# A change to a kernel

A Trainium2 kernel in raw Bass. Each change is traced through the code before it is run; then its result is given, and at the end why.

## The inputs

From the reference program:

~~~python
kernel_name = 'mk_cond_resid_d4_seqx_r4_45e015'
~~~

The reference program's inputs, by name, type and shape:

~~~text
x: float32 [2, 1024, 256]
cond_1024: float32 [2, 256]
L0_cond_W_q: float32 [256, 256]
L0_cond_b_q: float32 [256]
L0_cond_W_kv: float32 [256, 512]
L0_cond_b_kv: float32 [512]
L0_cond_no_op_k: float32 [1, 16, 1, 16]
L0_cond_no_op_v: float32 [1, 16, 1, 16]
L0_cond_W_proj: float32 [256, 256]
L0_cond_b_proj: float32 [256]
L1_cond_router_w: float32 [8, 256]
L1_cond_router_t_w: float32 [8, 256]
L1_cond_router_bias: float32 [8]
L1_cond_sw1: float32 [512, 256]
L1_cond_sw3: float32 [512, 256]
L1_cond_sw2: float32 [256, 512]
L1_cond_rw1: float32 [8, 128, 256]
L1_cond_rw2: float32 [8, 256, 128]
L2_cond_weight_matrix: float32 [512, 256]
L2_cond_W_proj: float32 [256, 256]
L2_cond_b_proj: float32 [256]
L3_cond_Wx: float32 [256, 1024]
L3_cond_Wh: float32 [256, 1024]
L3_cond_b: float32 [1024]
~~~

## The kernel

This version passes the check below. Parts that the changes do not touch are left out, as marked.

~~~python
from contextlib import ExitStack
import concourse.bass as bass
from concourse import mybir
F32 = mybir.dt.float32
ALU = mybir.AluOpType
ACT = mybir.ActivationFunctionType
AX = mybir.AxisListType
PE_ENGINE = mybir.EngineType.PE
P = 128
B, T, D = 2, 1024, 256
C = D // P
HEADS = 16
HS = 512
E = 8
G4 = 4 * D
TOP_K = 2
EPS = 1e-9
U = 8
NB = U * B
BATCHES = T // U
LEAD = 3
READY = 2 * U
J = 4
HC = D // J
GI, GF, GO, GC = 0, 1, 2, 3
UNITS = 3
KS = P // 32
BLOCKS = UNITS * KS
FOLD = (0, 1, 2, 3, 4)
FOLD_1, FOLD_2 = 3, 7
SMALL = {}
def _pack_small():
    at = 0
    for name, width in (("cond", C * B), ("b_q", C), ("b_kv", 2 * C), ("no_k", C), ("no_v", C),
                        ("b_proj2", C), ("router", C * E), ("router_t", C * E), ("router_bias", E),
                        ("head", C * HEADS), ("before", E * E), ("ident", P), ("own", NB), ("pick", P),
                        ("sum_tiles", NB), ("mine", 2 * E), ("b_proj", D)):
        SMALL[name] = (at, at + width)
        at += width
    return at
N_SMALL = _pack_small()
def cond_stack_kernel(nc, x, small, wkv, wq, wproj, up, we, down, wproj2, wu, wx, wh, bias_z, y):
    ctx = ExitStack()
    with ctx:
        def sb(name, shape):
            return ctx.enter_context(nc.sbuf_tensor(name, shape, F32))
        def sem(name):
            return ctx.enter_context(nc.semaphore(name))
# ... lines 49 to 52 left out
        up_sb = sb("up_sb", [P, C, J, 4 * P])
        we_sb = sb("we_sb", [P, C, D])
# ... lines 55 to 60 left out
        def part(name, pattern=None, **kw):
            ap = small_sb[:, SMALL[name][0]:SMALL[name][1]]
            return ap.rearrange(pattern, **kw) if pattern else ap
# ... lines 64 to 72 left out
        before = part("before", "p (e f) -> p e f", e=E)
# ... lines 74 to 86 left out
        value_w = sb("value_w", [P, D])
# ... lines 88 to 91 left out
        down_e = sb("down_e", [P, BLOCKS, D])
# ... lines 93 to 97 left out
        x1_first = sb("x1_first", [P, C, J, 32])
        fall_both = sb("fall_both", [P, 2, E])
        w1 = sb("w1", [B * HEADS, NB])
        w1_own = sb("w1_own", [P, NB])
        x1 = sb("x1", [P, C, J, 32])
# ... lines 103 to 126 left out
        half_act = sb("half_act", [P, P])
# ... lines 128 to 131 left out
        hid_t = sb("hid_t", [P, BLOCKS * 32])
# ... lines 133 to 136 left out
        WIN = 2 * U
        h_ring = sb("h_ring", [P, U, C, WIN])
        NCELL = C * B
# ... lines 140 to 143 left out
        BANK = 512
        psum = ctx.enter_context(nc.psum_tensor("psum", [P, 8 * BANK], F32))
        bank = [psum[:, n * BANK:(n + 1) * BANK] for n in range(8)]
# ... lines 147 to 150 left out
        T_I, Z_C = 3 * BANK + HC, 4 * BANK
# ... lines 152 to 154 left out
        def by_row(ap):
            return ap.rearrange("p (c r) -> p c r", r=32)
# ... lines 157 to 161 left out
        cell_c = cell_all.rearrange("p (q k) -> p q k", k=4)[:, :, 3]
        units = bank[5]
        scores_b = bank[5][0:B * HEADS, 0:NB]
        route_b = bank[5][:, 32:32 + E]
        partial_b = bank[7][:, 0:D]
        x3_b = bank[7][:, D:D + C * NB].rearrange("p (c t) -> p c t", c=C)
        attn_b = bank[7][:, D + C * NB:D + 2 * C * NB].rearrange("p (c t) -> p c t", c=C)
        scores_first_b = bank[6][0:B * HEADS, 64:64 + LEAD * NB]
        attn_first_b = bank[6][:, 128:128 + 2 * C * NB].rearrange("p (c n t) -> p c n t", c=C, n=2)
# ... lines 171 to 198 left out
        xa_in = sem("xa_in")
        x_ready = sem("x_ready")
        first_scores = sem("first_scores")
        first_w1 = sem("first_w1")
        w1_out = sem("w1_out")
        own_first = sem("own_first")
        own_out = sem("own_out")
        attn_made = sem("attn_made")
        x1_out = sem("x1_out")
# ... lines 208 to 210 left out
        ratio_out = sem("ratio_out")
        s_in = sem("s_in")
        s_out = sem("s_out")
        inv_in = sem("inv_in")
        inv_out = sem("inv_out")
        stream_made = sem("stream_made")
        gate_step = sem("gate_step")
        gates_out = sem("gates_out")
        up_made = sem("up_made")
        gelu_out = sem("gelu_out")
        hid_a_out = sem("hid_a_out")
        hid_s_out = sem("hid_s_out")
        hid_e_out = sem("hid_e_out")
        hid_st = sem("hid_st")
        hid_e0t = sem("hid_e0t")
        hid_e1t = sem("hid_e1t")
        down_made = sem("down_made")
        partial_out = sem("partial_out")
        x3_made = sem("x3_made")
        x3_out = sem("x3_out")
        moved = sem("moved")
        bias_scaled = sem("bias_scaled")
        x_bias = sem("x_bias")
        f_based = sem("f_based")
        i_based = sem("i_based")
        x_injected = sem("x_injected")
# ... lines 237 to 253 left out
        def _(sp):
            sp.dma_start(small_sb[:, :], small).then_inc(small_in, 16)
            sp.dma_start(wkv_sb[:], wkv).then_inc(w_in["wkv"], 16)
            sp.dma_start(wq_sb[:], wq).then_inc(w_in["wq"], 16)
            sp.dma_start(x_first[:].rearrange("p n c t -> p n (c t)"),
                         x[0:LEAD].rearrange("n p k -> p n k")).then_inc(w_in["x_first"], 16)
            for name, dst, src in (("wproj", wproj_sb, wproj), ("we", we_sb, we), ("down", down_sb, down),
                                   ("up", up_sb, up), ("wproj2", wproj2_sb, wproj2), ("wu", wu_sb, wu)):
                sp.dma_start(dst[:], src).then_inc(w_in[name], 16)
            sp.dma_start(bias_sb[:], bias_z).then_inc(w_in["bias_z"], 16)
            sp.dma_start(wx_sb[:], wx).then_inc(w_in["wx"], 16)
            sp.dma_start(wh_sb[:], wh).then_inc(w_in["wh"], 16)
            def load_a(n):
                sp.dma_start(x_a[:].rearrange("p c t -> p (c t)"), n).then_inc(xa_in, 16)
            def load_s(n):
                sp.dma_start(x_s[:].rearrange("p c t -> p (c t)"), n).then_inc(xs_in, 16)
            load_a(x[LEAD - 1])
            load_s(x[LEAD])
            sp.wait_ge(xa_in, 16)
            sp.wait_ge(xs_in, 16)
            sp.sem_inc(x_ready, READY + U)
            with sp.Fori(0, BATCHES) as i:
                sp.wait_ge(x1_out, i * U + (READY + U))
                load_a(x[bass.ds(i + LEAD, 1), :, :].rearrange("n p k -> p (n k)"))
                sp.wait_ge(route_made, i * U + (READY + U))
                load_s(x[bass.ds(i + (LEAD + 1), 1), :, :].rearrange("n p k -> p (n k)"))
                sp.wait_ge(xa_in, i * 16 + 32)
                sp.wait_ge(xs_in, i * 16 + 32)
                sp.sem_inc(x_ready, U)
                sp.wait_ge(y_made, i * U + U)
                sp.dma_start(y[bass.ds(i, 1), :, :].rearrange("n p k -> p (n k)"),
                             y_sb[:].rearrange("p c t -> p (c t)")).then_inc(y_stored, 16)
            sp.wait_ge(y_stored, 16 * (BATCHES + 1))
        @block.gpsimd
        def _(pool):
# ... lines 289 to 295 left out
            pool.sem_inc(h_read, READY + U)
            pool.memset(w1_own[:, :], 0.0).then_inc(cleared, 1)
            pool.memset(value_w[:, :], 0.0).then_inc(cleared, 1)
            pool.memset(own_both[:, :], 0.0).then_inc(cleared, 1)
            pool.memset(x1_first[:], 0.0).then_inc(cleared, 1)
            pool.memset(x1[:], 0.0).then_inc(cleared, 1)
            pool.memset(route_t[:, :], 0.0).then_inc(cleared, 1)
            pool.memset(h_ring[:, :, :, :], 0.0).then_inc(cleared, 1)
            pool.memset(one[:, :], 1.0).then_inc(cleared, 1)
            pool.memset(half[:, :], 0.5).then_inc(cleared, 1)
            pool.wait_ge(cleared, 9)
            pool.memset(w1_own[32:33, :], 1.0).then_inc(cleared, 1)
            pool.memset(own_both[32:33, :], 1.0).then_inc(cleared, 1)
            pool.wait_ge(cleared, 11)
            def add_eight(terms, out, at):
                pool.wait_ge(gate_step, at)
                pool.tensor_tensor(terms[:, :, 0:4], terms[:, :, 0:4], terms[:, :, 4:8], ALU.add).then_inc(gate_step, 1)
                pool.wait_ge(gate_step, at + 1)
                pool.tensor_tensor(terms[:, :, 0:2], terms[:, :, 0:2], terms[:, :, 2:4], ALU.add).then_inc(gate_step, 1)
                pool.wait_ge(gate_step, at + 2)
                pool.tensor_tensor(out, terms[:, :, 0:1], terms[:, :, 1:2], ALU.add).then_inc(gate_step, 1)
            def gates(count, u_tanh):
                rivals = sel[:, :].unsqueeze(1).to_broadcast([P, E, E])
                own_sel = sel[:, :].unsqueeze(2).to_broadcast([P, E, E])
                pool.sem_clear(gate_step)
                pool.wait_ge(fall_out, count)
                pool.tensor_tensor(num[:, :], one[:, :], u_tanh, ALU.add)
                pool.tensor_tensor(rest[:, :], one[:, :], u_tanh, ALU.subtract).then_inc(ratio_in, U)
                pool.wait_ge(ratio_out, count)
                pool.tensor_tensor(num[:, :], num[:, :], ratio[:, :], ALU.mult).then_inc(gate_step, 1)
                for k in range(4):
# ... lines 327 to 329 left out
                pool.tensor_tensor(rest[:, :], num[:, :], one[:, :], ALU.add).then_inc(s_in, U)
                pool.wait_ge(s_out, count)
                pool.tensor_tensor(sel[:, :], s_all[:, :], router_bias, ALU.add).then_inc(gate_step, 1)
                pool.wait_ge(gate_step, 6)
# ... lines 334 to 357 left out
                pool.tensor_tensor(comb_b[:, :], top[:, :], bad[:, :].to_broadcast([P, E]),
                                   ALU.mult).then_inc(gate_step, 1)
                pool.wait_ge(inv_out, count)
                pool.tensor_tensor(comb[:, :], s_top[:, :], inv[:, :].to_broadcast([P, E]),
                                   ALU.mult).then_inc(gate_step, 1)
# ... lines 363 to 368 left out
                pool.wait_ge(gate_step, 30)
            def weigh(count):
                pool.wait_ge(gelu_out, count)
                return pool.tensor_tensor(hid_e[:, :].rearrange("p (e n) -> p e n", e=2), gelu_act[:, :, :],
                                          gate_w[:, :].unsqueeze(2).to_broadcast([P, 2, P]), ALU.mult)
            def move():
                return pool.tensor_copy(x3[:, :, 0:NB], x3[:, :, NB:2 * NB])
            gates(U, fall_both[:, 0, :])
            weigh(U).then_inc(hid_e_out, U)
# ... lines 378 to 391 left out
                pool.tensor_tensor(y_sb[:, :, :], x3[:, :, 0:NB], half_h[:, :, :], ALU.add).then_inc(y_made, U)
                pool.wait_ge(y_made, i * U + U)
                move().then_inc(moved, U)
        @block.scalar
        def _(act):
            act.preload_act_table_set("gelu_and_others")
            def fall_tanh(count):
                act.wait_ge(route_made, count)
                nc.scalar.activation(fall[:, :], route_b, ACT.Tanh, scale=-1.0 / 32).then_inc(fall_out, U)
            def unit_acts(count):
                act.wait_ge(up_made, count)
                nc.scalar.activation(half_act[:, :], units[:, 0:P], ACT.Tanh, scale=0.5)
                nc.scalar.activation(gelu_act[:, :, :].rearrange("p e n -> p (e n)"), units[:, 2 * P:4 * P],
                                     ACT.Gelu).then_inc(gelu_out, U)
            def take_partial(count, up_to):
                act.wait_ge(down_made, count)
                nc.scalar.activation(partial[:, :], partial_b, ACT.Copy).then_inc(partial_out, up_to)
            act.wait_ge(first_scores, 1)
            act.wait_ge(score_out, 2)
            nc.scalar.activation(w1_first[:, :], scores_first_b, ACT.Tanh, bias=score_b[:, 0:1],
                                 scale=0.5).then_inc(first_w1, 1)
            act.wait_ge(route_made, READY)
            nc.scalar.activation(fall_both[:, :, :], route_first_b, ACT.Tanh, scale=-1.0 / 32).then_inc(fall_out, READY)
            def take_fold(k):
                act.wait_ge(fold_made, k + 1)
                nc.scalar.activation(down_e[:, k, :], bank[FOLD[k % len(FOLD)]][:, 0:D], ACT.Copy,
                                     scale=(0.5 if k < KS else 1.0) / (1 + TOP_K)).then_inc(fold_out, 1)
            for k in range(FOLD_1):
                take_fold(k)
            unit_acts(U)
            act.wait_ge(u_in_out, 1)
            nc.scalar.activation(u_act[:, :, :], u_in[:, :, :], ACT.Gelu).then_inc(u_out, 1)
            for k in range(FOLD_1, BLOCKS):
                take_fold(k)
            act.wait_ge(hid_e_out, U)
            unit_acts(2 * U)
            take_partial(READY, READY)
            with act.Fori(READY, READY + T, U) as t:
                for u in range(U):
                    now = act.snap(t + (u + 1))
                    step = slice(u * B, (u + 1) * B)
                    act.wait_ge(f_turned, now)
                    nc.scalar.activation(f_act[:, :].rearrange("p (c b) -> p c b", b=B),
                                         by_row(t_f)[:, :, step], ACT.Tanh).then_inc(a_f, 1)
                    act.wait_ge(i_and_c_in, act.snap(t * 2 + (2 * u + 2)))
                    nc.scalar.activation(i_and_c_out.rearrange("p g (c b) -> p g c b", b=B),
                                         i_and_c[:, :, :, step], ACT.Tanh).then_inc(terms_in, 1)
                    act.wait_ge(o_made, now)
                    nc.scalar.activation(o_act[:, :].rearrange("p (c b) -> p c b", b=B),
                                         by_row(z_o)[:, :, step], ACT.Tanh)
                    act.wait_ge(cell, now)
                    nc.scalar.activation(c_tanh, cell_c, ACT.Tanh).then_inc(cell_tanh, 1)
                    if u == 2:
                        take_partial(now, U)
                    elif u == 1:
                        fall_tanh(now)
                        nc.scalar.activation(w1[:, :], scores_b, ACT.Tanh, bias=score_b[:, 0:1],
                                             scale=0.5).then_inc(w1_out, U)
                    elif u == 5:
                        unit_acts(now)
        @block.vector
        def _(dve):
            def pairs(ap):
                return ap.unsqueeze(2).to_broadcast([P, C, B])
            nc.vector.memset(partial_b, 0.0).then_inc(bank_clear, 1)
            nc.vector.memset(cell_all, 0.0).then_inc(bank_clear, 1)
            nc.vector.memset(addend[:, :], 1.0).then_inc(terms_set, 1)
            nc.vector.memset(o_act[:, :], 0.0).then_inc(terms_set, 1)
            dve.wait_ge(cleared, 11)
# ... lines 461 to 468 left out
            dve.wait_ge(diff_made, 2)
            for dst, src in ((k_heads, k_diff), (v_heads, v_diff)):
                for m in range(C):
                    nc.vector.tensor_tensor(dst[:, m, :, :],
                                            head[:, m, :].unsqueeze(1).to_broadcast([P, B, HEADS]),
                                            src[:, m, :].unsqueeze(2).to_broadcast([P, B, HEADS]),
                                            ALU.mult).then_inc(heads_made, 1)
            dve.wait_ge(score_made, 1)
            nc.vector.tensor_copy(score_w[:, :, :].rearrange("p c r -> p (c r)"),
                                  bank[1][:, 0:C * B * HEADS]).then_inc(score_out, 1)
            nc.vector.tensor_scalar(score_b[:, :], bank[2][0:B * HEADS, 0:1], 0.5, None,
                                    ALU.mult).then_inc(score_out, 1)
            def mask(src, done, up_to):
                nc.vector.scalar_tensor_tensor(out=w1_own[0:B * HEADS, :], in0=src, scalar=1.0, in1=own,
                                               op0=ALU.add, op1=ALU.mult).then_inc(done, up_to)
            def invert_ratio(count):
                dve.wait_ge(ratio_in, count)
                nc.vector.reciprocal(ratio[:, :], rest[:, :]).then_inc(ratio_out, U)
            def invert_s(count):
                dve.wait_ge(s_in, count)
                nc.vector.reciprocal(s_all[:, :], rest[:, :]).then_inc(s_out, U)
            def invert_inv(count):
                dve.wait_ge(inv_in, count)
                nc.vector.reciprocal(inv[:, :], den_eps[:, :]).then_inc(inv_out, U)
            def attended(dst, attn, src):
                nc.vector.tensor_tensor(dst[:, :, :, 0:NB], attn.unsqueeze(2).to_broadcast([P, C, J, NB]),
                                        src.unsqueeze(2).to_broadcast([P, C, J, NB]), ALU.add).then_inc(x1_out, U)
            def hidden_a(count):
                dve.wait_ge(gelu_out, count)
                nc.vector.scalar_tensor_tensor(out=hid_a[:, :], in0=half_act[:, :], scalar=1.0, in1=units[:, 0:P],
                                               op0=ALU.add, op1=ALU.mult).then_inc(hid_a_out, U)
            def hidden_s(count):
                dve.wait_ge(hid_a_out, count)
                nc.vector.tensor_tensor(hid_s[:, :], hid_a[:, :], units[:, P:2 * P], ALU.mult).then_inc(hid_s_out, U)
            def turn(unit, src, done, up_to):
                nc.vector.transpose(hid_t[:, unit * P:(unit + 1) * P], src).then_inc(done, up_to)
            def layer3(up_to):
                nc.vector.tensor_tensor(x3[:, :, NB:2 * NB].rearrange("p c (u b) -> p c u b", b=B),
                                        x3_b.rearrange("p c (u b) -> p c u b", b=B),
                                        cond_t[:, :, :].unsqueeze(2).to_broadcast([P, C, U, B]),
                                        ALU.add).then_inc(x3_out, up_to)
            def bias_x(up_to):
                nc.vector.tensor_copy(z_x, bias_sb[:, :, :]).then_inc(x_bias, up_to)
            def base_f(up_to):
                nc.vector.tensor_copy(z_f, z_x[:, GF, :]).then_inc(f_based, up_to)
            dve.wait_ge(w_in["we"], 16)
            for c in range(C):
                at = we_sb[:, c, c * P:(c + 1) * P]
                nc.vector.tensor_tensor(at, at, ident, ALU.add).then_inc(we_ident, 1)
            dve.wait_ge(value_made, 1)
            nc.vector.tensor_copy(value_w[0:B * HEADS, :], bank[3][0:B * HEADS, 0:D]).then_inc(value_out, 1)
            nc.vector.tensor_tensor(value_w[B * HEADS:B * HEADS + 1, :], bank[3][B * HEADS:B * HEADS + 1, 0:D],
                                    b_proj, ALU.add).then_inc(value_out, 1)
            dve.wait_ge(first_w1, 1)
# ... lines 523 to 526 left out
            mask(w1_first[:, 2 * NB:3 * NB], own_first, 1)
            dve.wait_ge(value_made, 2)
            nc.vector.tensor_copy(route_t[0:B, :], route_t_b).then_inc(value_out, 1)
            dve.wait_ge(w_in["x_first"], 16)
            dve.wait_ge(attn_made, 1)
            attended(x1_first, attn_first_b[:, :, 0, :], x_first[:, 0, :, :])
            attended(x1, attn_first_b[:, :, 1, :], x_first[:, 1, :, :])
            invert_ratio(U)
            invert_s(U)
            hidden_a(U)
            hidden_s(U)
            dve.wait_ge(hid_s_out, U)
            turn(0, hid_s[:, :], hid_st, READY)
            dve.wait_ge(u_made, 1)
            nc.vector.tensor_tensor(u_in[:, :, :], u_b, pairs(b_proj2), ALU.add).then_inc(u_in_out, 1)
            dve.wait_ge(w_in["bias_z"], 16)
            nc.vector.tensor_scalar(bias_sb[:, 0:GC, :], bias_sb[:, 0:GC, :], 0.5, None,
                                    ALU.mult).then_inc(bias_scaled, 1)
            dve.wait_ge(w_in["wx"], 16)
# ... lines 546 to 551 left out
            turn(1, hid_e[:, 0:P], hid_e0t, READY)
            turn(2, hid_e[:, P:2 * P], hid_e1t, READY)
            invert_ratio(2 * U)
            dve.wait_ge(w_in["wh"], 16)
            nc.vector.tensor_scalar(wh_sb[:, :, 0:GC * D], wh_sb[:, :, 0:GC * D], 0.25, None,
                                    ALU.mult).then_inc(wh_scaled, 1)
            nc.vector.tensor_scalar(wh_sb[:, :, GC * D:], wh_sb[:, :, GC * D:], 0.5, None,
                                    ALU.mult).then_inc(wh_scaled, 1)
            invert_s(2 * U)
            hidden_a(2 * U)
            hidden_s(2 * U)
            dve.wait_ge(fold_out, BLOCKS)
            dve.wait_ge(terms_set, 2)
            nc.vector.memset(factor, 0.0).then_inc(terms_set, 1)
            dve.wait_ge(terms_set, 3)
            nc.vector.memset(factor_q[:, :, 3], 0.5).then_inc(terms_set, 1)
            nc.vector.tensor_scalar(c_tanh.rearrange("p (c b) -> p c b", b=B), cond, 2.0, None,
                                    ALU.mult).then_inc(terms_set, 1)
            dve.wait_ge(bias_scaled, 1)
            bias_x(READY)
            dve.wait_ge(x3_made, READY)
            dve.wait_ge(cond_done, 1)
            layer3(READY)
            dve.wait_ge(hid_s_out, 2 * U)
            turn(0, hid_s[:, :], hid_st, U)
            invert_inv(2 * U)
# ... lines 578 to 580 left out
            def close(slot):
                nc.vector.scalar_tensor_tensor(out=h_ring[:, slot, :, WIN - B:WIN],
                                               in0=o_act[:, :].rearrange("p (c b) -> p c b", b=B), scalar=1.0,
                                               in1=c_tanh.rearrange("p (c b) -> p c b", b=B),
                                               op0=ALU.add, op1=ALU.mult).then_inc(hid, 1)
            with dve.Fori(READY, READY + T, U) as t:
                now = t
                for u in range(U):
# ... lines 589 to 593 left out
                    if u == 0:
                        nc.vector.tensor_copy(z_i, z_x[:, GI, :]).then_inc(i_based, U)
                        nc.vector.transpose(z_c, z_x[:, GC, :])
                        nc.vector.transpose(z_o, z_x[:, GO, :]).then_inc(x_turned, U)
                    elif u == 1:
                        dve.wait_ge(x_ready, now)
                        dve.wait_ge(stream_made, now)
                        attended(x1, attn_b, x_a[:, :, :])
                    elif u == 2:
                        turn(2, hid_e[:, P:2 * P], hid_e1t, U)
                    elif u == 3:
                        dve.wait_ge(w1_out, now)
                        mask(w1[:, :], own_out, U)
                    elif u == 4:
                        invert_s(now)
                        dve.wait_ge(x3_made, now)
                        dve.wait_ge(moved, now)
                        layer3(U)
                    elif u == 7:
                        hidden_s(now)
                        invert_inv(now)
                        dve.wait_ge(hid_s_out, now)
                        turn(0, hid_s[:, :], hid_st, U)
                    dve.wait_ge(f_made, now)
                    nc.vector.transpose(t_f, z_f).then_inc(f_turned, 1)
# ... lines 619 to 629 left out
                    if u == 1:
                        dve.wait_ge(hid_e_out, now)
                        turn(1, hid_e[:, 0:P], hid_e0t, U)
                    elif u == 2:
                        invert_ratio(now)
                    elif u == 5:
                        bias_x(U)
                    elif u == 6:
                        hidden_a(now)
            dve.wait_ge(cell_tanh, READY + T)
            close(U - 1)
        @block.tensor
        def _(pe):
            pe.wait_ge(bank_clear, 2)
            pe.wait_ge(small_in, 16)
            pe.wait_ge(w_in["wkv"], 16)
            for m in range(2 * C):
                for c in range(C):
                    last = nc.tensor.matmul(bank[0][:, m * B:(m + 1) * B], wkv_sb[:, c, m * P:(m + 1) * P],
                                            cond[:, c, :], start=(c == 0), stop=(c == C - 1))
            last.then_inc(kv_made, 1)
            pe.wait_ge(w_in["wq"], 16)
            pe.wait_ge(heads_made, C)
            for c in range(C):
                for m in range(C):
                    nc.tensor.matmul(bank[1][:, c * B * HEADS:(c + 1) * B * HEADS],
                                     wq_sb[:, m, c * P:(c + 1) * P],
                                     k_heads[:, m, :, :].rearrange("p b h -> p (b h)"),
                                     start=(m == 0), stop=(m == C - 1))
            for m in range(C):
                last = nc.tensor.matmul(bank[2][0:B * HEADS, 0:1], k_heads[:, m, :, :].rearrange("p b h -> p (b h)"),
                                        b_q[:, m:m + 1], start=(m == 0), stop=(m == C - 1))
            last.then_inc(score_made, 1)
            def scores():
                for c in range(C):
                    nc.tensor.matmul(scores_b, score_w[:, c, :], x_s[:, c, :], start=(c == 0), stop=(c == C - 1))
            def attend(attn, weights):
                for c in range(C):
                    for j in range(J):
                        last = nc.tensor.matmul(attn[32 * j:32 * (j + 1), c],
                                                value_w[:, c * P + 32 * j:c * P + 32 * (j + 1)], weights,
                                                start=True, stop=True, skip_group_check=True)
                return last
            def route(out, src):
                for c in range(C):
                    for j in range(J):
                        nc.tensor.matmul(out[32 * j:32 * (j + 1), :], src[:, c, j, :], router[:, c, :],
                                         start=(c == 0), stop=False, skip_group_check=True)
                nc.tensor.matmul(out, pick, route_t[:, :], start=False, stop=True,
                                 skip_group_check=True).then_inc(route_made, U)
            def up_mm(c, src):
                for j in range(J):
                    last = nc.tensor.matmul(units[32 * j:32 * (j + 1), :], src[:, c, 0, :], up_sb[:, c, j, :],
                                            start=(c == 0), stop=(c == C - 1), skip_group_check=True)
                return last
            def tile_mm(j, lhs, rhs, first):
                return nc.tensor.matmul(partial_b[32 * j:32 * j + NB, :], lhs, rhs, start=first, stop=False,
                                        skip_group_check=True)
            def stream_mm(src):
                for c in range(C):
                    last = tile_mm(c, src[:, c, 0, 0:NB], we_sb[:, c, :], True)
                return last
            def down_mm(unit):
                for k in range(KS):
                    blk = unit * KS + k
                    last = tile_mm((3, 0, 1, 2)[k], hid_t[:, blk * 32:blk * 32 + NB], down_e[:, blk, :],
                                   unit == 0 and k in (0, KS - 1))
                return last
            def sum_mm():
                for c in range(C):
                    for j in range(J):
                        last = nc.tensor.matmul(x3_b[32 * j:32 * (j + 1), c, :],
                                                partial[:, c * P + 32 * j:c * P + 32 * (j + 1)], sum_tiles,
                                                start=True, stop=True, skip_group_check=True)
                return last
            wh_v = wh_sb[:, :, :].rearrange("p c (g j m) -> p c g j m", g=4, j=J)
            wx_v = wx_sb[:, :, :].rearrange("p c (g j m) -> p c g j m", g=4, j=J)
            def inject():
                for c in range(C):
                    for j in range(J):
                        last = nc.tensor.matmul(z_x[32 * j:32 * j + NB, :, :], x3[:, c, NB:2 * NB], wx_v[:, c, :, j, :],
                                                start=False, stop=(c == C - 1), skip_group_check=True)
                return last
            pe.wait_ge(w_in["wproj"], 16)
            pe.wait_ge(heads_made, 2 * C)
            for m in range(C):
                nc.tensor.matmul(bank[3][0:B * HEADS, 0:D], v_heads[:, m, :, :].rearrange("p b h -> p (b h)"),
                                 wproj_sb[:, m, :], start=(m == 0), stop=(m == C - 1), skip_group_check=True)
            for m in range(C):
                last = nc.tensor.matmul(bank[3][B * HEADS:B * HEADS + 1, 0:D], no_v[:, m:m + 1], wproj_sb[:, m, :],
                                        start=(m == 0), stop=(m == C - 1), skip_group_check=True)
            last.then_inc(value_made, 1)
            for c in range(C):
                last = nc.tensor.matmul(route_t_b, cond[:, c, :], router_t[:, c, :],
                                        start=(c == 0), stop=(c == C - 1))
            last.then_inc(value_made, 1)
            pe.wait_ge(w_in["x_first"], 16)
            pe.wait_ge(score_out, 1)
            for c in range(C):
                last = nc.tensor.matmul(scores_first_b.rearrange("p (n t) -> p n t", n=LEAD),
                                        score_w[:, c, :], x_first[:, :, c, :], start=(c == 0), stop=(c == C - 1))
            last.then_inc(first_scores, 1)
            pe.wait_ge(value_out, 2)
            pe.wait_ge(own_first, 1)
            attend(attn_first_b, own_both[:, :].rearrange("p (n t) -> p n t", n=2)).then_inc(attn_made, 1)
            pe.wait_ge(value_out, 3)
            pe.wait_ge(x1_out, U)
            route(route_first_b[:, 0, :], x1_first)
            pe.wait_ge(x1_out, 2 * U)
            route(route_first_b[:, 1, :], x1)
            def fold(k):
                if k >= len(FOLD):
                    pe.wait_ge(fold_out, k - len(FOLD) + 1)
                for c in range(C):
                    last = nc.tensor.matmul(bank[FOLD[k % len(FOLD)]][:, 0:D], down_sb[:, c, k, :], we_sb[:, c, :],
                                            start=(c == 0), stop=(c == C - 1))
                last.then_inc(fold_made, 1)
            pe.wait_ge(we_ident, C)
            pe.wait_ge(w_in["down"], 16)
            for k in range(FOLD_1):
                fold(k)
            pe.wait_ge(w_in["up"], 16)
            pe.wait_ge(fall_out, READY)
            for c in range(C):
                last = up_mm(c, x1_first)
            last.then_inc(up_made, U)
            stream_mm(x1_first).then_inc(stream_made, READY)
            pe.wait_ge(w_in["wproj2"], 16)
            for m in range(C):
                for c in range(C):
                    last = nc.tensor.matmul(u_b[:, m, :],
                                            wproj2_sb[:, c, m * P:(m + 1) * P],
                                            cond[:, c, :], start=(c == 0), stop=(c == C - 1))
            last.then_inc(u_made, 1)
            for k in range(FOLD_1, FOLD_2):
                fold(k)
            pe.wait_ge(hid_s_out, U)
            for c in range(C):
                last = up_mm(c, x1)
            last.then_inc(up_made, U)
            pe.wait_ge(w_in["wu"], 16)
            pe.wait_ge(u_out, 1)
            for c in range(C):
                for m in range(C):
                    last = nc.tensor.matmul(cond_b[:, c, :], wu_sb[:, m, c * P:(c + 1) * P],
                                            u_act[:, m, :], start=(m == 0), stop=(m == C - 1))
            last.then_inc(cond_made, 1)
            for k in range(FOLD_2, BLOCKS):
                fold(k)
            pe.wait_ge(hid_e1t, READY)
            pe.wait_ge(fold_out, BLOCKS)
            for unit in range(UNITS):
                last = down_mm(unit)
            last.then_inc(down_made, READY)
            pe.wait_ge(partial_out, READY)
            sum_mm().then_inc(x3_made, READY)
            pe.wait_ge(wx_scaled, 1)
            pe.wait_ge(x3_out, READY)
            pe.wait_ge(x_bias, READY)
            inject().then_inc(x_injected, READY)
            pe.wait_ge(own_first, 2)
            attend(attn_b, w1_own[:, :])
            stream_mm(x1)
            pe.wait_ge(wh_scaled, 2)
            def recur_row(z, g, row, prev):
                for c in range(C):
                    for j in range(J):
                        last = nc.tensor.matmul(z[32 * j:32 * j + row + B, :],
                                                h_ring[:, prev, c, WIN - B - row:WIN], wh_v[:, c, g, j, :],
                                                start=False, stop=(c == C - 1), skip_group_check=True)
                return last
            def recur_column(z, g, row, prev):
                for m in range(C):
                    for c in range(C):
                        for j in range(J):
                            last = nc.tensor.matmul(by_row(z)[32 * j:32 * (j + 1), m, row:row + B],
                                                    wh_v[:, c, g, j, 32 * m:32 * (m + 1)],
                                                    h_ring[:, prev, c, WIN - B:WIN],
                                                    start=False, stop=(c == C - 1), skip_group_check=True)
                return last
            with nc.Fori(READY, READY + T, U, engines=(PE_ENGINE,), head_slot={PE_ENGINE: 0}) as t:
                for u in range(U):
                    prev = (u - 1) % U
                    now = pe.snap(t + (u + 1))
                    pe.wait_ge(hid, now)
                    if u == 0:
                        pe.wait_ge(f_based, now)
                    recur_row(z_f, GF, u * B, prev).then_inc(f_made, 1)
                    if u == 0:
                        pe.wait_ge(i_based, now)
                    recur_row(z_i, GI, u * B, prev).then_inc(i_made, 1)
                    if u == 0:
                        pe.wait_ge(x_turned, now)
                    recur_column(z_c, GC, u * B, prev).then_inc(i_and_c_in, 1)
                    recur_column(z_o, GO, u * B, prev).then_inc(o_made, 1)
                    if u == 0:
                        pe.wait_ge(hid_st, now)
                        down_mm(0).then_inc(stream_made, U)
                    elif u == 1:
                        pe.wait_ge(x1_out, now)
                        pe.wait_ge(x_ready, now)
                        scores()
                        route(route_b, x1)
                    elif u == 2:
                        pe.wait_ge(hid_e0t, now)
                        down_mm(1)
                        pe.wait_ge(hid_e1t, now)
                        down_mm(2).then_inc(down_made, U)
                    elif u == 3:
                        pe.wait_ge(partial_out, now)
                        sum_mm()
                        pe.wait_ge(own_out, now)
                        attend(attn_b, w1_own[:, :])
                        stream_mm(x1).then_inc(x3_made, U)
                    elif u == 4:
                        up_mm(0, x1)
                    elif u == 5:
                        up_mm(1, x1).then_inc(up_made, U)
                    elif u == 6:
                        pe.wait_ge(x_bias, now)
                        inject().then_inc(x_injected, U)
_INS = ("x", "small", "wkv", "wq", "wproj", "up", "we", "down", "wproj2", "wu", "wx", "wh", "bias_z")
def kernel(**inputs):
    import numpy as np
    import concourse.bacc as bacc
    from concourse.bass_utils import run_bass_kernel_spmd
    a = {k: np.asarray(v) for k, v in inputs.items()}
    def fold_rows(w):
        n = w.shape[1]
        return w.reshape(4, 2, 32, n).transpose(0, 2, 1, 3).reshape(P, C, n)
    def fold_cols(w):
        n = w.shape[0]
        return w.reshape(n, 4, 2, 32).transpose(0, 2, 1, 3).reshape(n, D)
    def plain_rows(w):
        return w.reshape(-1, P, w.shape[1]).transpose(1, 0, 2)
    def vector(v):
        return plain_rows(v.reshape(-1, 1))[:, :, 0]
    def on_rows(w, first=0):
        out = np.zeros((P, w.shape[1]), w.dtype)
        out[first:first + w.shape[0]] = w
        return out
    f = np.float32
    heads = (np.arange(D)[:, None] // (D // HEADS) == np.arange(HEADS)[None, :]).astype(f)
    before = (np.arange(E)[None, :] < np.arange(E)[:, None]).astype(f).reshape(1, E * E)
# ... lines 874 to 898 left out
    ups = fold_rows(np.concatenate(ups).T).reshape(P, C, J, 4 * P)
    sw2 = a["L1_cond_sw2"].reshape(D, J, 1, KS, 32)
    rw2 = a["L1_cond_rw2"].reshape(J, 2, D, KS, 32).transpose(2, 0, 1, 3, 4)
    downs = np.concatenate([sw2, rw2], axis=2).transpose(0, 2, 3, 1, 4).reshape(D, BLOCKS * P)
    downs = fold_rows(downs).reshape(P, C, BLOCKS, P)
# ... lines 904 to 921 left out
    for name in _INS:
        v = np.ascontiguousarray(arrays[name])
        feed[f"in_{name}"] = v
        args.append(nc.dram_tensor(f"in_{name}", v.shape, mybir.dt.from_np(v.dtype), kind="ExternalInput").ap())
    args.append(nc.dram_tensor("out_y", (BATCHES, P, C * NB), F32, kind="ExternalOutput").ap())
# ... lines 927 to 932 left out
~~~

## The check

Each version is built for the chip and then run in the instruction-level simulator with its race detector on. The run must end, and the outputs must be finite and agree with the reference within bounds. A version can fail by a data race, a semaphore race, a deadlock, NaN or inf, wrong values, a read of memory that it has not written, or a refusal by the build. The simulator fills memory that was never written with NaN and refuses most reads of bytes that still belong to an earlier tile.

## Change 1, to the kernel above

~~~diff
--- before.py
+++ after.py
@@ -217,6 +217,8 @@
         gate_step = sem("gate_step")
         gates_out = sem("gates_out")
         up_made = sem("up_made")
+        up_e_made = sem("up_e_made")
+        half_out = sem("half_out")
         gelu_out = sem("gelu_out")
         hid_a_out = sem("hid_a_out")
         hid_s_out = sem("hid_s_out")
@@ -398,11 +400,16 @@
             def fall_tanh(count):
                 act.wait_ge(route_made, count)
                 nc.scalar.activation(fall[:, :], route_b, ACT.Tanh, scale=-1.0 / 32).then_inc(fall_out, U)
-            def unit_acts(count):
+            def shared_act(count):
                 act.wait_ge(up_made, count)
-                nc.scalar.activation(half_act[:, :], units[:, 0:P], ACT.Tanh, scale=0.5)
+                nc.scalar.activation(half_act[:, :], units[:, 0:P], ACT.Tanh, scale=0.5).then_inc(half_out, U)
+            def expert_act(count):
+                act.wait_ge(up_e_made, count)
                 nc.scalar.activation(gelu_act[:, :, :].rearrange("p e n -> p (e n)"), units[:, 2 * P:4 * P],
                                      ACT.Gelu).then_inc(gelu_out, U)
+            def unit_acts(count):
+                shared_act(count)
+                expert_act(count)
             def take_partial(count, up_to):
                 act.wait_ge(down_made, count)
                 nc.scalar.activation(partial[:, :], partial_b, ACT.Copy).then_inc(partial_out, up_to)
@@ -441,14 +448,16 @@
                                          by_row(z_o)[:, :, step], ACT.Tanh)
                     act.wait_ge(cell, now)
                     nc.scalar.activation(c_tanh, cell_c, ACT.Tanh).then_inc(cell_tanh, 1)
-                    if u == 2:
+                    if u == 3:
                         take_partial(now, U)
                     elif u == 1:
                         fall_tanh(now)
                         nc.scalar.activation(w1[:, :], scores_b, ACT.Tanh, bias=score_b[:, 0:1],
                                              scale=0.5).then_inc(w1_out, U)
                     elif u == 5:
-                        unit_acts(now)
+                        shared_act(now)
+                    elif u == 7:
+                        expert_act(now)
         @block.vector
         def _(dve):
             def pairs(ap):
@@ -494,7 +503,7 @@
                 nc.vector.tensor_tensor(dst[:, :, :, 0:NB], attn.unsqueeze(2).to_broadcast([P, C, J, NB]),
                                         src.unsqueeze(2).to_broadcast([P, C, J, NB]), ALU.add).then_inc(x1_out, U)
             def hidden_a(count):
-                dve.wait_ge(gelu_out, count)
+                dve.wait_ge(half_out, count)
                 nc.vector.scalar_tensor_tensor(out=hid_a[:, :], in0=half_act[:, :], scalar=1.0, in1=units[:, 0:P],
                                                op0=ALU.add, op1=ALU.mult).then_inc(hid_a_out, U)
             def hidden_s(count):
@@ -606,6 +615,7 @@
                         mask(w1[:, :], own_out, U)
                     elif u == 4:
                         invert_s(now)
+                    elif u == 5:
                         dve.wait_ge(x3_made, now)
                         dve.wait_ge(moved, now)
                         layer3(U)
@@ -665,9 +675,8 @@
                     nc.tensor.matmul(scores_b, score_w[:, c, :], x_s[:, c, :], start=(c == 0), stop=(c == C - 1))
             def attend(attn, weights):
                 for c in range(C):
-                    for j in range(J):
-                        last = nc.tensor.matmul(attn[32 * j:32 * (j + 1), c],
-                                                value_w[:, c * P + 32 * j:c * P + 32 * (j + 1)], weights,
+                    for j in range(0, P, 64):
+                        last = nc.tensor.matmul(attn[j:j + 64, c], value_w[:, c * P + j:c * P + j + 64], weights,
                                                 start=True, stop=True, skip_group_check=True)
                 return last
             def route(out, src):
@@ -677,23 +686,27 @@
                                          start=(c == 0), stop=False, skip_group_check=True)
                 nc.tensor.matmul(out, pick, route_t[:, :], start=False, stop=True,
                                  skip_group_check=True).then_inc(route_made, U)
-            def up_mm(c, src):
+            SHARED, EXPERTS, ALL = slice(0, 2 * P), slice(2 * P, 4 * P), slice(0, 4 * P)
+            def up_mm(c, which, first, src):
                 for j in range(J):
-                    last = nc.tensor.matmul(units[32 * j:32 * (j + 1), :], src[:, c, 0, :], up_sb[:, c, j, :],
-                                            start=(c == 0), stop=(c == C - 1), skip_group_check=True)
+                    last = nc.tensor.matmul(units[32 * j:32 * (j + 1), which], src[:, c, 0, :], up_sb[:, c, j, which],
+                                            start=first, stop=not first, skip_group_check=True)
                 return last
-            def tile_mm(j, lhs, rhs, first):
-                return nc.tensor.matmul(partial_b[32 * j:32 * j + NB, :], lhs, rhs, start=first, stop=False,
-                                        skip_group_check=True)
+            def up_all(src):
+                up_mm(1, ALL, True, src)
+                up_mm(0, EXPERTS, False, src).then_inc(up_e_made, U)
+                up_mm(0, SHARED, False, src).then_inc(up_made, U)
             def stream_mm(src):
-                for c in range(C):
-                    last = tile_mm(c, src[:, c, 0, 0:NB], we_sb[:, c, :], True)
+                for j in range(J):
+                    c, half_of = j // 2, slice(j % 2 * P, (j % 2 + 1) * P)
+                    last = nc.tensor.matmul(partial_b[32 * j:32 * j + NB, half_of], src[:, c, 0, 0:NB],
+                                            we_sb[:, c, half_of], start=True, stop=False, skip_group_check=True)
                 return last
             def down_mm(unit):
                 for k in range(KS):
                     blk = unit * KS + k
-                    last = tile_mm((3, 0, 1, 2)[k], hid_t[:, blk * 32:blk * 32 + NB], down_e[:, blk, :],
-                                   unit == 0 and k in (0, KS - 1))
+                    last = nc.tensor.matmul(partial_b[32 * k:32 * k + NB, :], hid_t[:, blk * 32:blk * 32 + NB],
+                                            down_e[:, blk, :], start=False, stop=False, skip_group_check=True)
                 return last
             def sum_mm():
                 for c in range(C):
@@ -750,9 +763,7 @@
                 fold(k)
             pe.wait_ge(w_in["up"], 16)
             pe.wait_ge(fall_out, READY)
-            for c in range(C):
-                last = up_mm(c, x1_first)
-            last.then_inc(up_made, U)
+            up_all(x1_first)
             stream_mm(x1_first).then_inc(stream_made, READY)
             pe.wait_ge(w_in["wproj2"], 16)
             for m in range(C):
@@ -764,9 +775,8 @@
             for k in range(FOLD_1, FOLD_2):
                 fold(k)
             pe.wait_ge(hid_s_out, U)
-            for c in range(C):
-                last = up_mm(c, x1)
-            last.then_inc(up_made, U)
+            pe.wait_ge(gelu_out, U)
+            up_all(x1)
             pe.wait_ge(w_in["wu"], 16)
             pe.wait_ge(u_out, 1)
             for c in range(C):
@@ -789,7 +799,6 @@
             inject().then_inc(x_injected, READY)
             pe.wait_ge(own_first, 2)
             attend(attn_b, w1_own[:, :])
-            stream_mm(x1)
             pe.wait_ge(wh_scaled, 2)
             def recur_row(z, g, row, prev):
                 for c in range(C):
@@ -812,8 +821,6 @@
                     prev = (u - 1) % U
                     now = pe.snap(t + (u + 1))
                     pe.wait_ge(hid, now)
-                    if u == 0:
-                        pe.wait_ge(f_based, now)
                     recur_row(z_f, GF, u * B, prev).then_inc(f_made, 1)
                     if u == 0:
                         pe.wait_ge(i_based, now)
@@ -823,31 +830,33 @@
                     recur_column(z_c, GC, u * B, prev).then_inc(i_and_c_in, 1)
                     recur_column(z_o, GO, u * B, prev).then_inc(o_made, 1)
                     if u == 0:
+                        stream_mm(x1)
                         pe.wait_ge(hid_st, now)
                         down_mm(0).then_inc(stream_made, U)
                     elif u == 1:
                         pe.wait_ge(x1_out, now)
-                        pe.wait_ge(x_ready, now)
                         scores()
                         route(route_b, x1)
                     elif u == 2:
                         pe.wait_ge(hid_e0t, now)
                         down_mm(1)
+                    elif u == 3:
                         pe.wait_ge(hid_e1t, now)
-                        down_mm(2).then_inc(down_made, U)
-                    elif u == 3:
+                        down_mm(2)
+                        pe.wait_ge(own_out, now)
+                        attend(attn_b, w1_own[:, :]).then_inc(down_made, U)
+                    elif u == 4:
                         pe.wait_ge(partial_out, now)
-                        sum_mm()
-                        pe.wait_ge(own_out, now)
-                        attend(attn_b, w1_own[:, :])
-                        stream_mm(x1).then_inc(x3_made, U)
-                    elif u == 4:
-                        up_mm(0, x1)
+                        sum_mm().then_inc(x3_made, U)
+                        up_mm(1, SHARED, True, x1)
                     elif u == 5:
-                        up_mm(1, x1).then_inc(up_made, U)
+                        up_mm(0, ALL, False, x1).then_inc(up_made, U)
                     elif u == 6:
                         pe.wait_ge(x_bias, now)
                         inject().then_inc(x_injected, U)
+                    else:
+                        pe.wait_ge(hid_s_out, now)
+                        up_mm(1, EXPERTS, False, x1).then_inc(up_e_made, U)
 _INS = ("x", "small", "wkv", "wq", "wproj", "up", "we", "down", "wproj2", "wu", "wx", "wh", "bias_z")
 def kernel(**inputs):
     import numpy as np
~~~

### Trace

1. The diff in order.
 - New semaphores `up_e_made` and `half_out`.
 - ACT: `unit_acts` splits into `shared_act` (bank 5, columns 0:128) and `expert_act` (columns 256:512). `take_partial` moves from u=2 to u=3; the expert Gelu moves from u=5 to u=7.
 - DVE: `hidden_a` waits on `half_out`; `layer3` moves from u=4 to u=5.
 - PE: `attend` uses 64-column tiles. `up_mm` gains a column slice and `first`; `up_all` is new. `stream_mm` spreads over four quadrants of bank 7, and `down_mm` never starts a group.
 - PE prologue: `up_all` twice, a new `gelu_out` wait, and `stream_mm(x1)` removed.
 - PE loop: the `f_based` and `x_ready` waits go; stream, down, attend, sum and up are rescheduled.

2. Does `stream_mm` followed by `down_mm` with `start=False` give the right sums? Quadrants 0 and 1 receive c=0, columns 0:128 and 128:256; quadrants 2 and 3 receive c=1 likewise. The Trainium skill's PSUM page says a starting matmul clears the bits of the whole bank on the quadrants it writes. In each quadrant one half therefore holds data with bits set, and the other half has clear bits. `down_mm(0)` adds in the first half and overwrites the second, setting its bits; units 1 and 2 add everywhere. `sum_mm` contracts over the four groups of 16 rows, so each column gets c=0, c=1 and twelve blocks once. The tile permutation `(3, 0, 1, 2)` no longer matters.

3. Can another start in bank 7 clear bits midway? Between `stream_mm(x1)` at u=0 and `down_mm(2)` at u=3, PE runs `scores` and `route` in bank 5 and recurrences into the z regions. `attend` starts in bank 7 only after `down_mm(2)`, and clears bits without touching data. In the prologue, the old code already needed quadrants 0 and 1 kept between `stream_mm(x1_first)` and `down_mm`; a full-partition start there would have broken it too.

4. Bank 5 in the loop. At u=4, `up_mm(1, SHARED, True, x1)` clears all bits and writes 0:256. At u=5, `up_mm(0, ALL, False, x1)` adds in 0:256 and overwrites 256:512. At u=7, `up_mm(1, EXPERTS, False, x1)` adds in 256:512. Both halves hold the sum over c. `up_all` also covers c=1 and c=0 for each slice.

5. Are the bank 5 readers apart from the writers? At t=16, `up_made` goes 16 to 24, ACT u=5 waits for 22, and `half_out` becomes 24. `hidden_a` at u=6 waits for 23, and `hidden_s` raises `hid_s_out` to 24. PE at u=7 waits for exactly 24 before writing the experts, so both DVE reads are over. `up_e_made` becomes 24, ACT waits for 24, and Gelu reads. The next bank 5 write is `scores` at the next u=1, behind `hid`. That value needs the `cell_tanh` of step u=0, which follows Gelu in ACT's strict FIFO. Closed.

6. Prologue: `up_e_made` rises before `up_made`, so ACT runs Gelu straight after `shared_act`. `hidden_a(U)` now waits only for `half_out`, so DVE may read columns 0:128 of bank 5 while ACT reads 256:512. The PSUM page counts two reading engines on one bank and quadrant as a collision on silicon. Both accesses are reads of disjoint bytes, so no data depends on their order. Whether the simulator's detector counts read against read is not shown. This stays open as a risk, at the first and second `unit_acts`. PE's second `up_all` is guarded by both `hid_s_out` and `gelu_out`, so no write joins the overlap.

7. Bank 7 in the loop. At u=1, DVE's `attended` waits for `stream_made` (18, met by 24), which comes after stream and `down_mm(0)`. PE does not write bank 7 again until it has waited on `x1_out`. `down_made` rises on `attend`, issued after `down_mm(2)`; the TensorE page states that matmuls complete in program order. ACT reads the partial at u=3, and PE waits `partial_out` (21, met by 24) before `sum_mm`. `layer3` at u=5 waits for `x3_made` (22, met by 24). The next bank 7 write, at u=0, follows the u=6 `x_bias` wait; `bias_x` sits later in DVE's u=5 than `layer3`, which also guards `inject`'s read of `x3`.

8. Is `x_ready` still covered on PE? DVE waits for `x_ready` before `attended`, whose completion raises `x1_out`, and PE waits for that before `scores`. `x1` is overwritten only after `stream_made`, behind the u=7 expert read and the u=0 stream read. `x1` in the first trip is the prologue's, so the removed prologue stream is replaced by the one at u=0.

9. Is `f_based` covered? The calls of `base_f` are left out. Its `up_to` argument suggests one call before the loop and one per batch, unlike `i_based`. PE first waits `hid`, raised by DVE's `close`; if `base_f` precedes that close in DVE's FIFO, the removed wait was redundant. The printed lines do not contradict this.

10. Cycles? DVE u=3 needs ACT u=1; PE u=3 needs that mask; ACT u=3 needs PE u=3; PE u=4 needs ACT u=3; DVE u=5 needs PE u=4. All point forward. Pool's `weigh` now waits for Gelu at u=7. That needs `hid_s_out`, raised before `invert_inv`, and DVE next needs `hid_e_out` only at the following u=1. The Pool loop is partly left out, but `gates` already needs the u=7 `invert_inv`.

11. Operands: `attn[j:j + 64, c]` starts at partition 0 or 64 with 64 weight columns, and 32 or 16 moving columns; this is legal. Every `value_w` column is used once, as before.

12. No wrong sum, missing write or cycle was found. The riskiest printed access is the prologue's DVE and ACT reads of bank 5; within the loop, the u=7 expert write is closed by `pe.wait_ge(hid_s_out, now)`. A pass is the likelier forecast, with a bank conflict as the main alternative.

Verdict before the run: it passes the check (chance of passing: 66 in 100).

### Result

The version failed with a data race.

~~~text
PsumBankConflict: PSUM bank conflict (core 0): DVE READ(psum) and the earlier Activation READ(psum) both use PSUM bank 5, partitions 0-31, and nothing orders them: the earlier instruction is Activation instruction #7 and engine DVE is only synchronized with Activation instructions through #6.
Prior Instruction I-393 : ACT Activation out=[dt.float32@gelu_act_set:[[256, 128], [1, 256]]] in=[dt.float32@psum_set+2816:[[4096, 128], [1, 256]], 0, 1, 0] func=ActivationFunctionType.Gelu  update:S[gelu_out]+=8
Current Instruction I-576 : DVE TensorScalarPtr out=[dt.float32@hid_a_set:[[128, 128], [1, 128]]] in=[dt.float32@half_act_set:[[128, 128], [1, 128]], 1, dt.float32@psum_set+2560:[[4096, 128], [1, 128]]] op0=AluOpType.add reverse0=False op1=AluOpType.mult reverse1=False apply_transpose=False is_tensor_scalar_addr=False is_scalar_tensor_tensor=True is_tensor_tensor_scan=False negate_second_output=False  update:S[hid_a_out]+=8
~~~

## Trying a fix

Step 6 found this fault: ACT #7, I-393, is the prologue Gelu on bank 5 columns 256:512, and DVE I-576 is `hidden_a` on columns 0:128, behind `half_out` only, so DVE knows ACT through #6. Both prologue calls need `gelu_out`; the loop is ordered by `hid_s_out`.

~~~diff
--- before.py
+++ after.py
@@ -543,4 +543,5 @@
             invert_ratio(U)
             invert_s(U)
+            dve.wait_ge(gelu_out, U)
             hidden_a(U)
             hidden_s(U)
@@ -568,4 +569,5 @@
                                     ALU.mult).then_inc(wh_scaled, 1)
             invert_s(2 * U)
+            dve.wait_ge(gelu_out, 2 * U)
             hidden_a(2 * U)
             hidden_s(2 * U)
~~~

The counts 8 and 16 are those the two prologue Gelus reach, so each bank 5 read on DVE follows ACT's. The original kernel waited for the same counts at the same places, and neither Gelu needs the `hidden_a` it now precedes, so no cycle appears. Later `gelu_out` increments follow the counted ones on ACT. What remains is a hidden fault, most likely over the removed `f_based` wait, whose producer calls are not printed. Chance of passing: 84 in 100.

The patched version passed the check.

The run confirms that the version with both waits passes the check; it was not run on a chip. The patch cures the fault and gives up only the prologue overlap of `hidden_a` with the Gelu; the split in the loop stays. The second wait was not tested alone, though the same two calls meet there. The forecast's concern over the removed `f_based` wait did not show in this run.

## Why change 1 failed

The rule that decides the case is on the Trainium skill's PSUM page: two engines may not access one bank and quadrant at the same time, even for reads of disjoint columns. Before the change, `dve.wait_ge(gelu_out, count)` inside `hidden_a` kept its read behind the Gelu.

If the reads overlap in time, a run on the chip is harmed: the page measured the collision error and mostly wrong data for ScalarE-read with VectorE-read.

The trace in hindsight. Step 6 found the exact pair and left it open as a risk, but discounted it: "Both accesses are reads of disjoint bytes, so no data depends on their order." That is false on the chip. The page that the step cites says that read against read raises the collision and that colliding readers mostly get wrong data. The step quoted the collision but not its consequence, and left open whether the detector counts two reads.

The printed code settled the rest: no other wait in `hidden_a`, or between it and the Gelu at these calls, orders the two reads. Step 12 then ranked this unordered pair below a pass, although no line closed it.

The semaphore counts of steps 5 and 7 recount correctly, if DVE's `now`, which is likely reset in lines left out, is `t + (u + 1)` as on PE and ACT. Step 3 rests partly on the old code's behaviour rather than on a closing line. The second pair that step 6 named, at the second `unit_acts`, is guarded in the patched version by the second added wait.

To carry over. When one completion wait is split into an earlier one for part of a PSUM bank, check at every call site, prologue included, that the other engine's remaining access to that bank and quadrant is still ordered. Count two engines' unordered reads of one bank and quadrant as a conflict, even on disjoint columns.
